# A change to a kernel

A Trainium2 kernel in raw Bass. Each change is traced through the code before it is run; then its result is given, and at the end why.

## The inputs

From the reference program:

~~~python
kernel_name = 'mk_gnn_preln_d4_gnn_r16_9c8155'
~~~

The reference program's inputs, by name, type and shape:

~~~text
x: float32 [3125, 64]
src: int32 [100000]
dst: int32 [100000]
edge_attr_64: float32 [100000, 64]
L0_gnn_W: float32 [8, 64, 64]
L0_gnn_a: float32 [8, 128, 1]
L0_gnn_merge_kernel: float32 [512, 64]
L1_gnn_w1_l: float32 [64, 64]
L1_gnn_b1: float32 [64]
L1_gnn_w1_r: float32 [64, 64]
L1_gnn_w2_l: float32 [64, 64]
L1_gnn_b2: float32 [64]
L1_gnn_w2_r: float32 [64, 64]
L2_gnn_W: float32 [64, 128]
L2_gnn_b: float32 [64]
L3_gnn_W_att: float32 [64, 512]
L3_gnn_att_src: float32 [8, 64]
L3_gnn_att_dst: float32 [8, 64]
L3_gnn_bias_att: float32 [64]
L3_gnn_W1: float32 [64, 128]
L3_gnn_b1: float32 [128]
L3_gnn_W2: float32 [128, 64]
L3_gnn_b2: float32 [64]
L3_gnn_ln1_g: float32 [64]
L3_gnn_ln1_b: float32 [64]
L3_gnn_ln2_g: float32 [64]
L3_gnn_ln2_b: float32 [64]
~~~

## The kernel

This version passes the check below. Parts that the changes do not touch are left out, as marked.

~~~python
import math
from contextlib import ExitStack
import concourse.bass as bass
from concourse import mybir
from concourse.bass import OrderedEngineSet
F32 = mybir.dt.float32
BF16 = mybir.dt.bfloat16
F16 = mybir.dt.float16
I32 = mybir.dt.int32
ALU = mybir.AluOpType
ACT = mybir.ActivationFunctionType
AX = mybir.AxisListType
N, E, F, H = 3125, 100000, 64, 8
P = 125
W = N // P
T = 4
U = 8
G = E // (P * T)
ROWS = 100
EACH = E // ROWS
HALVES = EACH // (P * T)
# ... lines 22 to 24 left out
KV = G + V - 1
# ... lines 26 to 31 left out
WIDE = 112
# ... lines 33 to 38 left out
RING = 12
# ... lines 40 to 42 left out
NW = W * BLK // J
# ... lines 44 to 46 left out
GROUP = 4
# ... lines 48 to 53 left out
WIDEST = 7
PAIR = 2
IN_BANK = 4
# ... lines 57 to 59 left out
PART = 64
NP = -(-TILES // PART)
RING3 = 320
R3 = F + 1 + H
# ... lines 64 to 68 left out
        self.eng, self.sem, self.n = eng, sem, 0
# ... lines 70 to 74 left out
    last = steps // u - 1
# ... lines 76 to 84 left out
    with nc.Fori(1, last, 1, engines=OrderedEngineSet([eng.engine]), hint_back_edge=True) as q:
# ... lines 86 to 89 left out
def over(ap, shape):
    return ap.to_broadcast(list(shape))
# ... lines 92 to 104 left out
class Scope:
# ... lines 106 to 109 left out
    def sb(self, name, shape, dt=F32):
        return self.stack.enter_context(self.nc.sbuf_tensor(f"{self.tag}_{name}", shape, dt))
    def ps(self, name, shape=(128, 512)):
        return self.stack.enter_context(self.nc.psum_tensor(f"{self.tag}_{name}", list(shape), F32))
    def sem(self, name):
        return self.shared.take()
    def sems(self, name, n):
        return [self.sem(f"{name}{i}") for i in range(n)]
    def pool_dma_sems(self, name, n):
        return [self.stack.enter_context(self.nc.semaphore(f"{self.tag}_{name}{i}")) for i in range(n)]
# ... lines 120 to 122 left out
        last = v.tensor_copy(table[32 * i:32 * i + 1, :], windows[32 * i:32 * i + 1, i * each:(i + 1) * each])
# ... lines 124 to 126 left out
        self.nc, self.engine, self.kind, self.words, self.count, self.last = nc, engine, kind, words, count, -1
    def window(self, k):
        assert k == self.last + 1
        self.last = k
# ... lines 131 to 145 left out
def norm_scratch(s):
    s.mean, s.var, s.root = s.sb("mean", [P, W]), s.sb("var", [P, W]), s.sb("root", [P, W])
    s.cen, s.sq = s.sb("cen", [P, W, F]), s.sb("sq", [P, W, F])
    s.var_ready, s.root_ready, s.norms = s.sem("var_ready"), s.sem("root_ready"), 0
def layer_norm(nc, own, s, x, y, relu=True):
    v = nc.vector
    own(v.tensor_reduce(s.mean[:, :], x, AX.X, ALU.add))
    own(v.tensor_scalar(s.mean[:, :], s.mean[:, :], 1.0 / F, None, ALU.mult))
    own(v.tensor_tensor(s.cen[:, :, :], x, over(s.mean[:, :].unsqueeze(2), (P, W, F)), ALU.subtract))
# ... lines 155 to 160 stand in the diff
    own(v.tensor_tensor(s.mean[:, :], s.root[:, :], s.root[:, :], ALU.mult))
# ... lines 162 to 170 stand in the diff
def set_up(nc, m, io):
    with ExitStack() as stack:
        s = Scope(nc, stack, "setup", m.shared)
        loaded, made, iota_made = s.sem("loaded"), s.sem("made"), s.sem("iota_made")
        ints = s.sb("ints", [P, P], I32)
# ... lines 176 to 216 left out
def order_edges(nc, m):
    with ExitStack() as stack:
        s = Scope(nc, stack, "order", m.shared)
        finish, done = s.sb("finish", [ROWS, HALVES]), s.sb("done", [ROWS, HALVES, KV])
# ... lines 221 to 231 left out
        own_sem, to_pe, from_pe = s.sem("dve_step"), s.sem("operands_ready"), s.sem("sums_ready")
        ps = s.ps("sums")
# ... lines 234 to 236 left out
        def _(dve):
            own = Own(dve, own_sem)
# ... lines 239 to 279 left out
        def _(act):
            for i in range(T):
                act.wait_ge(codes_ready, i + 1)
                nc.scalar.activation(t.src_code[:, i, :], code_ps[i][0:P, 0:KV], ACT.Copy).then_inc(codes_copied, 1)
# ... lines 284 to 306 left out
class Count:
# ... lines 308 to 315 left out
        self.ps = [s.ps(f"count_ps{i}", (128, 2, 512)) for i in range(2)]
# ... lines 317 to 322 left out
    def sp(self, sp):
        nc, m = self.nc, self.m
        def store(q, j, place):
# ... lines 326 to 328 left out
            for lo, hi in ((0, WIDE), (WIDE, P)):
                sp.dma_start(row[lo:hi, :], self.sum[j % DEEP][lo:hi, :, :].rearrange("p a c -> p (a c)")).then_inc(self.sum_out[j % DEEP], 16)
# ... lines 331 to 335 left out
    def values(self, table, k, n, count=UV):
# ... lines 337 to 340 left out
    def dve(self, dve):
        nc, m, v = self.nc, self.m, self.nc.vector
        def add(q, j):
            k, b = UV * q + j, j % 2
            dve.wait_ge(self.count_ready, k + 1)
            if early(q, j, 1):
                v.tensor_copy(self.sum[0][:, :, :], self.ps[0][0:P, :, 0:CW // 2]).then_inc(self.sum_ready, 1)
# ... lines 348 to 366 left out
    def act(self, act):
        nc, m = self.nc, self.m
        def step(q, j):
            k, b = UV * q + j, j % 2
            for t in range(T):
                last = nc.scalar.activation(self.off[b][:, t, :], m.node_iota[:, :], ACT.Abs,
                                            bias=m.fine.src_code[:, t, bass.ds(k, 1)])
            last.then_inc(self.off_ready, 1)
            if not early(q, j, 2):
                act.wait_ge(self.count_ready, k - 1)
            act.wait_ge(self.off_ready, k + 1)
            nc.scalar.activation(self.src_hot[b][:, :, :], self.off[b][:, :, :], ACT.Relu, scale=-1.0,
                                 bias=m.ones[0:P, 0:1]).then_inc(self.src_hot_ready, 1)
        rounds(nc, act, step, None, KV, UV)
# ... lines 381 to 395 left out
class Tables:
    def __init__(self, nc, s, m):
# ... lines 398 to 400 left out
        self.vec, self.h_turned = s.sb("vec", [F, 2 * H]), m.arena[0:F, used:used + N]
        self.score_rows = m.arena[0:H, used + N:used + 3 * N].rearrange("h (a n) -> h a n", a=2)
        self.ps_t = [s.ps(f"turned{i}") for i in range(2)]
        self.ps_v, self.ps_s = s.ps("vec_ps"), s.ps("score_ps")
        self.own_sem = s.sem("dve_step")
        self.h_ready, self.turned, self.copied = s.sem("h_ready"), s.sem("turned"), s.sem("copied")
        self.vec_ready, self.vec_copied = s.sem("vec_ready"), s.sem("vec_copied")
        self.scores_ready, self.rows_ready, self.rows_copied = s.sem("scores_ready"), s.sem("rows_ready"), s.sem("rows_copied")
        self.written = s.sem("written")
        self.chunks = (W + 3) // 4
    def write(self, block, count):
        nc, m, s = self.nc, self.m, self.s
        @block.vector
        def _(dve):
            own = Own(dve, self.own_sem)
            v = nc.vector
            layer_norm(nc, own, s, m.x[:, :, :], m.h[:, :, :])
            v.memset(s.mean[:, 0:1], 0.0).then_inc(self.h_ready, 1)
            dve.wait_ge(self.vec_ready, 1)
            v.tensor_copy(self.vec[:, :], self.ps_v[0:F, 0:2 * H]).then_inc(self.vec_copied, 1)
            dve.wait_ge(self.scores_ready, 1)
# ... lines 422 to 475 left out
def attend(nc, m, tag):
    blocks = [(p, w0, n) for p in range(0, H, PAIR) for w0, n in BLOCKS]
    steps = [(b, w) for b in range(len(blocks)) for w in range(W)]
    with ExitStack() as stack:
        s = Scope(nc, stack, tag, m.shared)
        size, used = WIDEST * P, 0
        z, near, raw, laid = [], [], [], []
# ... lines 483 to 490 left out
        inv = s.sb("inv", [P, PAIR, WIDEST])
# ... lines 492 to 495 left out
        h_ready, laid_out, added, bent, raised = (s.sem(n) for n in ("h_ready", "laid_out", "added", "bent", "raised"))
# ... lines 497 to 508 left out
        def _(sp):
            def load_near(b):
                p, w0, n = blocks[b]
# ... lines 512 to 516 left out
            def load_raw(k):
                b, w = steps[k]
                p, w0, n = blocks[b]
# ... lines 520 to 532 left out
        def _(pool):
# ... lines 534 to 538 left out
            def gather(b):
                p, w0, n = blocks[b]
# ... lines 541 to 559 left out
        def _(dve):
            v = nc.vector
            def add(k):
# ... lines 563 to 567 left out
                rows = near_rows(b)
# ... lines 569 to 573 left out
            def weigh(k):
# ... lines 575 to 577 left out
                for c in range(2):
                    lo, hi = per * c * P, min(per * (c + 1), n) * P
# ... lines 580 to 642 left out
        def _(pe):
# ... lines 644 to 656 left out
            def add_up(k):
# ... lines 658 to 662 left out
                for c in range(-(-n // IN_BANK)):
                    lo, hi = c * IN_BANK * P, min((c + 1) * IN_BANK, n) * P
# ... lines 665 to 680 left out
            pe.wait_ge(h_ready, 1)
# ... lines 682 to 692 left out
        self.chunks = [(w, min(AT_ONCE, W - w)) for w in range(0, W, AT_ONCE)]
# ... lines 694 to 703 left out
        self.sb = [arena[:, i, :, :] for i in range(HELD)]
# ... lines 705 to 710 left out
        for lo, hi in ((0, WIDE), (WIDE, P)):
# ... lines 712 to 714 left out
def count_sum(nc, m, tag, turn_no, with_tiles=False):
    held = m.held
    order = range(held.first[turn_no], held.first[turn_no] + held.per)
    chunks = [held.chunks[held.order[x]] for x in order]
    with ExitStack() as stack:
# ... lines 720 to 722 left out
        ps = [s.ps(f"ps{i}") for i in range(2)]
        turned_ps = [s.ps(f"turned_ps{i}") for i in range(2)]
        h_ready, sums_ready, sums_copied, turned, done = (
            s.sem(n) for n in ("h_ready", "sums_ready", "sums_copied", "turned", "done"))
# ... lines 727 to 742 left out
        def _(dve):
            nc.vector.memset(h_one[:, :, F:F + 1], 1.0)
            nc.vector.tensor_copy(h_one[:, :, 0:F], m.h[:, :, :]).then_inc(h_ready, 1)
            for c, (w, n) in enumerate(chunks):
# ... lines 747 to 752 left out
                dve.wait_ge(turned, c + 1)
                nc.vector.tensor_copy(m.acc[:, w:w + n, 0:F + 1], turned_ps[c % 2][0:P, 0:n * (F + 1)].rearrange(
                    "p (w f) -> p w f", f=F + 1)).then_inc(done, 1)
        @block.scalar
        def _(act):
            for c, (w, n) in enumerate(chunks):
                act.wait_ge(sums_ready, c + 1)
                if c >= 2:
                    act.wait_ge(turned, c - 1)
                nc.scalar.activation(sums[c % 2][:, 0:n * P], ps[c % 2][0:F + 1, 0:n * P], ACT.Copy).then_inc(sums_copied, 1)
        @block.tensor
        def _(pe):
            def turn(c):
                w, n = chunks[c]
                pe.wait_ge(sums_copied, c + 1)
                if c >= 2:
                    pe.wait_ge(done, c - 1)
# ... lines 770 to 772 left out
                last.then_inc(turned, 1)
            pe.wait_ge(h_ready, 1)
# ... lines 775 to 792 left out
class Tiles:
# ... lines 794 to 797 left out
        self.bounds, self.last = s.sb("bounds", [TILE, W - 1]), s.sb("last_of_tile", [TILE, TB])
        self.flags, self.finish = s.sb("flags", [TILE, TB, W - 1]), s.sb("finish", [TILE, TB])
        self.index_i, self.index = s.sb("index_i", [TILE, TB], I32), s.sb("index", [TILE, TB])
        self.done = [s.sb(f"done{b}", [TILE, KT]) for b in range(TB)]
        self.tile_f, self.window_f = s.sb("tile_f", [TILE, KT]), s.sb("window_f", [TILE, KT])
        self.src_ps = s.ps("src_ps", (128, 2, 512))
        self.ps = s.ps("tiles_ps", (128, 2, 512))
# ... lines 805 to 808 left out
    def gpsimd(self, pool):
        g = self.nc.gpsimd
        g.memset(self.src_i[:, :, :], 0).then_inc(self.cleared, 1)
        g.memset(self.dst_i[:, :, :], -1).then_inc(self.cleared, 1)
        g.iota(self.index_i[:, :], pattern=[[TILE, TB]], base=0, channel_multiplier=1).then_inc(self.cleared, 1)
# ... lines 814 to 826 left out
        own = Own(dve, self.step)
        self.own = own
# ... lines 829 to 856 left out
        v, m, own = self.nc.vector, self.m, self.own
# ... lines 858 to 877 left out
    def relate(self, dve):
# ... lines 879 to 882 left out
        self.own(v.scalar_tensor_tensor(rel, window, -float(P), self.ps[:, :, 0:KT // 2], ALU.mult, ALU.add))
def tile_sum(nc, m, tag, edge_attr):
    rounds_n, batches = -(-STEPS2 // U), (TILES + U - 1) // U
    with ExitStack() as stack:
        s = Scope(nc, stack, tag, m.shared)
        rows = s.sb("rows", [TILE, RING, U, F])
        attr = s.sb("attr", [TILE, RING, U, F])
        hot = [s.sb(f"hot{i}", [TILE, U, P]) for i in range(4)]
        sum_ps = [s.ps(f"sum_ps{i}") for i in range(4)]
        hot_ready, msg_ready, sums_ready, acc_ready, zeroed = (
            s.sem(n) for n in ("hot_ready", "msg_ready", "sums_ready", "acc_ready", "zeroed"))
# ... lines 894 to 899 stand in the diff
        def steps_of(r):
            return range(U * r, min(U * r + U, STEPS2))
        def finished(b):
            return b - RING + 4
        @block.sync
        def _(sp):
            for b in range(batches):
                if b == RING:
                    windows3.load(sp)
                if b == 4 * RING:
                    windows3.fill(sp)
# ... lines 911 to 913 left out
                whole = n if b + 1 < batches else n - 1
                first = b * U * TILE
                sp.dma_start(attr[:, b % RING, 0:whole, :], edge_attr[first:first + whole * TILE, :].rearrange(
                    "(t e) f -> e t f", e=TILE)).then_inc(attr_in[b % RING], 16)
                if whole < n:
# ... lines 919 to 927 stand in the diff
                    k = U * b + t
                    pool.indirect_dma_start(rows[:, b % RING, t, :], None, m.hidden_rows[:, :],
                                            bass.IndirectOffsetOnAxis(ap=m.tile_src[:, k:k + 1], axis=0)
                                            ).then_inc(rows_in[b % RING], 16)
        @block.vector
        def _(dve):
            v, unpack = nc.vector, Unpack(nc, nc.vector, mybir.EngineType.DVE, m.tile_words, W)
            def one_hot(r):
                if r >= 4:
                    dve.wait_ge(sums_ready, r - 3)
                v.tensor_tensor(hot[r % 4][:, :, :], over(m.tile_rel[:, U * r:U * r + U].unsqueeze(2), (TILE, U, P)),
                                over(m.node_row[:, :].unsqueeze(1), (TILE, U, P)), ALU.is_equal).then_inc(hot_ready, 1)
            def messages(b):
                dve.wait_ge(rows_in[b % RING], m.rows_base[b % RING] + 16 * U * (b // RING) + 16 * tiles_of(b))
                dve.wait_ge(attr_in[b % RING], 16 * (b // RING + 1) + (16 if b + 1 == batches else 0))
                v.tensor_tensor(rows[:, b % RING, :, :], rows[:, b % RING, :, :], attr[:, b % RING, :, :],
                                ALU.mult).then_inc(msg_ready, 1)
            def accumulate(r):
                dve.wait_ge(sums_ready, r + 1)
                for k in steps_of(r):
                    window = unpack.window(k)
                    if k:
                        dve.wait_ge(acc_ready, k)
                    here, j = m.acc[:, bass.ds(window, 1), 0:F], k - U * r
                    v.tensor_tensor(here, here, sum_ps[r % 4][0:P, j * F:(j + 1) * F].unsqueeze(1),
                                    ALU.add).then_inc(acc_ready, 1)
# ... lines 954 to 959 stand in the diff
                if r == 20:
                    windows3.select(dve)
                if r == 24:
                    windows3.relate(dve)
                if r + 1 < rounds_n:
                    one_hot(r + 1)
                if r + 1 < batches:
                    messages(r + 1)
                accumulate(r)
# ... lines 969 to 974 stand in the diff
                if r == 21:
                    windows3.pick_keys(pe)
                pe.wait_ge(hot_ready, r + 1)
                if r < batches:
# ... lines 979 to 981 left out
                flat = rows[:, :, :, :].rearrange("p b t f -> p (b t) f")
                for k in steps_of(r):
                    j, place = k - U * r, unpack.place(k, unpack.window(k), U * RING)
                    last = nc.tensor.matmul(sum_ps[r % 4][0:P, j * F:(j + 1) * F], hot[r % 4][:, j, :],
                                            flat[:, bass.ds(place, 1), :].rearrange("p a f -> p (a f)"),
# ... lines 987 to 990 left out
class Dense:
    def __init__(self, nc, s, m, ps_t, ps_o, tag):
        self.nc, self.m, self.ps_t, self.ps_o = nc, m, ps_t, ps_o
        self.turned_sb = s.sb(f"{tag}_sb", [128, W * P])
        self.ready, self.turned = s.sem(f"{tag}_in_ready"), s.sem(f"{tag}_turned")
        self.copied, self.out_ready = s.sem(f"{tag}_copied"), s.sem(f"{tag}_out")
        self.chunks = (W + 3) // 4
    def pe_turn(self, pe, cat, width):
        pe.wait_ge(self.ready, 1)
        for c in range(self.chunks):
            if c >= 2:
                pe.wait_ge(self.copied, c - 1)
            for w in range(4 * c, min(4 * c + 4, W)):
                o = (w % 4) * P
                last = self.nc.tensor.transpose(self.ps_t[c % 2][0:width, o:o + P], cat[:, w, 0:width], self.m.ident[0:P, 0:P])
            last.then_inc(self.turned, 1)
    def pe_out(self, pe, width, weight):
        pe.wait_ge(self.copied, self.chunks)
        for w in range(W):
            last = self.nc.tensor.matmul(self.ps_o[w // 8][0:P, (w % 8) * F:(w % 8 + 1) * F],
                                         self.turned_sb[0:width, w * P:(w + 1) * P], weight, start=True, stop=True)
        last.then_inc(self.out_ready, 1)
    def act(self, act, width):
        for c in range(self.chunks):
            act.wait_ge(self.turned, c + 1)
            n = P * (min(4 * c + 4, W) - 4 * c)
            self.nc.scalar.activation(self.turned_sb[0:width, 4 * c * P:4 * c * P + n], self.ps_t[c % 2][0:width, 0:n],
                                      ACT.Copy).then_inc(self.copied, 1)
    def banks(self):
        for b in range(4):
            n = min(8, W - 8 * b)
            yield 8 * b, n, self.ps_o[b][0:P, 0:n * F].rearrange("p (w f) -> p w f", f=F)
def finish_layer0(nc, m):
    with ExitStack() as stack:
        s = Scope(nc, stack, "l0end", m.shared)
        norm_scratch(s)
        own_sem = s.sem("dve_step")
        block = stack.enter_context(nc.Block())
        @block.vector
        def _(dve):
            own, v = Own(dve, own_sem), nc.vector
            own(v.scalar_tensor_tensor(m.gathered[:, :, :], m.gathered[:, :, :], 0.2, m.gathered[:, :, :], ALU.mult, ALU.max))
            own(v.tensor_tensor(m.x[:, :, :], m.x[:, :, :], m.gathered[:, :, :], ALU.add))
            layer_norm(nc, own, s, m.x[:, :, :], m.h[:, :, :])
        @block.scalar
        def _(act):
            norm_root(nc, act, s, 1)
        @block.sync
        def _(sp):
            for x in range(EARLY):
                m.held.load(sp, x)
def finish_mean(nc, m, tag, weight, bias, kind):
    with ExitStack() as stack:
# ... lines 1044 to 1092 stand in the diff
    own(v.tensor_copy(out, out_i))
    own(v.scalar_tensor_tensor(rest, out, -float(n), x, ALU.mult, ALU.add))
    own(v.scalar_tensor_tensor(out, rest, float(n), out, ALU.is_ge, ALU.add))
    own(v.scalar_tensor_tensor(out, rest, 0.0, out, ALU.is_ge, ALU.add))
    own(v.tensor_scalar(out, out, -1.0, None, ALU.add))
class Windows3:
# ... lines 1099 to 1105 left out
        self.bounds, self.last = s.sb("w3_bounds", [TILE, NW - 1]), s.sb("w3_last", [TILE, TB])
        self.flags, self.finish = s.sb("w3_flags", [TILE, TB, NW - 1]), s.sb("w3_finish", [TILE, TB])
        self.done = s.sb("w3_done", [TILE, TB, KJ])
# ... lines 1109 to 1117 left out
        self.ps, self.small = s.ps("w3_ps", (128, 2, 512)), s.ps("w3_small")
# ... lines 1119 to 1123 left out
    def gpsimd(self, pool):
        g = self.nc.gpsimd
        g.memset(self.dst_i[:, :, :], -1).then_inc(self.cleared, 1)
        g.memset(self.m.first_tile[:, :], 0).then_inc(self.cleared, 1)
        g.iota(self.index_i[:, :], pattern=[[TILE, TB]], base=0, channel_multiplier=1).then_inc(self.cleared, 1)
        g.iota(self.step_i[:, :], pattern=[[1, KJ]], base=0, channel_multiplier=0).then_inc(self.cleared, 1)
        g.iota(self.node_i[:, :], pattern=[[P, W]], base=0, channel_multiplier=1).then_inc(self.cleared, 1)
# ... lines 1131 to 1146 left out
    def fill(self, sp):
# ... lines 1148 to 1153 left out
        sp.dma_start(m.table3[N:N + BLK - P, :], self.zero[:, :]).then_inc(self.filled, 16)
# ... lines 1155 to 1162 left out
        own = Own(dve, self.step)
        self.own = own
# ... lines 1165 to 1204 left out
        v, m, own = self.nc.vector, self.m, self.own
# ... lines 1206 to 1221 left out
        before, inside = self.small[0:P, 64:64 + W], self.small[0:P, 128:128 + W]
# ... lines 1223 to 1239 left out
    def pick_keys(self, pe):
        nc = self.nc
        pe.wait_ge(self.to_pe, 2)
        for c in range(2):
            for b in range(TB):
                n = self.used(b)
                last = nc.tensor.matmul(self.ps[:, c, 0:KJ // 2], self.key[0:n, b, :],
                                        self.done[0:n, b, c * (KJ // 2):(c + 1) * (KJ // 2)],
                                        start=(b == 0), stop=(b == TB - 1))
        last.then_inc(self.from_pe, 1)
    def relate(self, dve):
        v = self.nc.vector
        dve.wait_ge(self.from_pe, 2)
        rel, window = (x.rearrange("p (c k) -> p c k", c=2) for x in (self.m.rel3[:, :], self.window_f[:, :]))
        self.own(v.scalar_tensor_tensor(rel, window, -float(J), self.ps[:, :, 0:KJ // 2], ALU.mult, ALU.add))
# ... lines 1255 to 1314 stand in the diff
                nc.scalar.activation(h_turned[:, 4 * c * P:4 * c * P + n], ps_t[c % 2][0:F, 0:n], ACT.Copy).then_inc(copied, 1)
# ... lines 1316 to 1337 stand in the diff
    groups = -(-STEPS3 // STEPS)
    with ExitStack() as stack:
        s = Scope(nc, stack, "l3", m.shared)
        rows = s.sb("rows", [TILE, RING3, R3])
        att = s.sb("att", [TILE, RING3, H])
# ... lines 1343 to 1347 left out
        of_values = m.values3[:, :, :].rearrange("p w c -> p (w c)")
# ... lines 1349 to 1351 left out
        near = spare[0:PART, :].rearrange("p (h e) -> p h e", h=H)
# ... lines 1353 to 1366 left out
        own_sem = s.sem("dve_step")
# ... lines 1368 to 1387 left out
        def _(sp):
# ... lines 1389 to 1407 left out
            sp.wait_ge(m.scattered, 16 * W)
# ... lines 1409 to 1422 left out
        def _(pool):
            nc.gpsimd.memset(key_i[2][:, :], -1).then_inc(keys_blank, 1)
            def tile_firsts(p, landed):
                n = part_tiles(p)
                pool.indirect_dma_start(tile_first[0:n, p, :], None, m.node_values[:, :],
                                        bass.IndirectOffsetOnAxis(ap=m.first_tile[0:n, p:p + 1], axis=0)).then_inc(landed, 16)
# ... lines 1429 to 1444 left out
        def _(dve):
            own, v = Own(dve, own_sem), nc.vector
            unpack = Unpack(nc, nc.vector, mybir.EngineType.DVE, m.words3, NW)
            def score(p):
# ... lines 1449 to 1481 left out
                v.tensor_copy(pack[N_, 3, :], over(key[N_, TILE - 1:TILE], (n, H))).then_inc(packed, 1)
            def join(p):
# ... lines 1484 to 1499 left out
                v.tensor_tensor(change[:, :], change[:, :], ends[:, 0:1], ALU.subtract).then_inc(change_ready, 1)
                own(v.tensor_copy(last_keys[:, 0:1], last_keys[:, n:n + 1]))
            def settle(p):
# ... lines 1503 to 1521 left out
                v.tensor_tensor(z[N_, :, :], z[N_, :, :], top[N_, :, :], ALU.subtract).then_inc(z_ready, 1)
            def build(g):
# ... lines 1524 to 1526 left out
                if o == 0:
                    ahead = min(HERE, KJ - STEPS * g)
                    v.tensor_tensor(here[:, 0:ahead, :], over(m.rel3[:, STEPS * g:STEPS * g + ahead].unsqueeze(2), (TILE, ahead, J)),
                                    over(m.window_iota[:, :].unsqueeze(1), (TILE, ahead, J)), ALU.is_equal).then_inc(here_ready, 1)
                    dve.wait_ge(here_ready, STEPS * g // HERE + 1)
                dve.wait_ge(step_ready, g + 1)
                v.tensor_tensor(hot[g % 3][:, 0:n, :, :], over(here[:, o:o + n, :].unsqueeze(2), (TILE, n, H, J)),
                                over(step_att[:, g % AHEAD, 0:n, :].unsqueeze(3), (TILE, n, H, J)), ALU.mult).then_inc(hot_ready, 1)
# ... lines 1535 to 1550 left out
            v.tensor_copy(select[:, :, :], over(m.ident[0:H, 0:H].unsqueeze(2), (H, H, J))).then_inc(select_ready, 1)
# ... lines 1552 to 1668 left out
def finish_layer3(nc, m, io, out):
    with ExitStack() as stack:
# ... lines 1671 to 1675 left out
        inv, less = s.sb("inv", [TILE, NW]), s.sb("less", [TILE, NW])
# ... lines 1677 to 1687 left out
        hidden = s.sb("hidden", [2 * F, W * P])
# ... lines 1689 to 1692 left out
        own_sem, blank, turned = s.sem("dve_step"), s.sem("blank"), s.sem("heads_turned")
# ... lines 1694 to 1700 left out
        ff_out, result_ready, written = s.sem("ff_out"), s.sem("result_ready"), s.sem("written")
        block = stack.enter_context(nc.Block())
        bias_att, b2, g1, c1, g2, c2 = (vectors[:, i * F:(i + 1) * F] for i in range(6))
        chunks = (W + 3) // 4
# ... lines 1705 to 1709 left out
        def _(dve):
            own, v = Own(dve, own_sem), nc.vector
            def divide(w):
                o = w * per
                here = m.acc[:, o:o + per, 0:F]
                v.tensor_tensor(here, here, over(inv[:, o:o + per].unsqueeze(2), (TILE, per, F)), ALU.mult).then_inc(acc_ready, 1)
            def by_head(ap, half):
                return ap.rearrange("f (b h a j) -> f b h a j", h=H // 2, a=2, j=J)[:, :, :, half, :]
            def add_back(g):
                w0, n = GROUP * g, len(blocks_of(g))
# ... lines 1720 to 1726 left out
            v.tensor_tensor(less[:, :], inv[:, :], m.loop3[:, :], ALU.mult).then_inc(less_ready, 1)
# ... lines 1728 to 1733 left out
            for w in range(W):
# ... lines 1735 to 1746 left out
                dve.wait_ge(turned, w + 1)
# ... lines 1748 to 1760 left out
            v.tensor_tensor(x1[:, :, :], x1[:, :, :], rowwise(c1), ALU.add).then_inc(dense1.ready, 1)
            dve.wait_ge(dense1.ready, 1)
# ... lines 1763 to 1772 left out
        def _(pool):
            nc.gpsimd.memset(own_turned[:, N:N + BLK - P], 0.0).then_inc(blank, 1)
        @block.tensor
        def _(pe):
            def turn(w):
# ... lines 1778 to 1783 left out
                last.then_inc(turned, 1)
# ... lines 1785 to 1822 left out
            pe.wait_ge(dense1.copied, chunks)
# ... lines 1824 to 1830 left out
            pe.wait_ge(ff_ready, chunks)
# ... lines 1832 to 1836 left out
        def _(act):
            act.wait_ge(less_out, 1)
            nc.scalar.activation(less_turned[:, :, :], ps_h[0][0:NW // 2, 0:2 * TILE].rearrange("w (a c) -> w a c", a=2),
                                 ACT.Copy).then_inc(less_copied, 1)
            for g in range(groups):
# ... lines 1842 to 1845 left out
                nc.scalar.activation(heads_sb[g % 2][:, 0:n], ps_h[g % 2][0:F, 0:n], ACT.Copy).then_inc(heads_copied, 1)
# ... lines 1847 to 1849 left out
            for c in range(chunks):
                act.wait_ge(ff_psum, c + 1)
                n = P * (min(4 * c + 4, W) - 4 * c)
                nc.scalar.activation(hidden[:, 4 * c * P:4 * c * P + n], ps_h[c % 2][:, 0:n], ACT.Relu,
                                     bias=ff1_b[:, 0:1]).then_inc(ff_ready, 1)
            norm_root(nc, act, s, 2)
        @block.sync
        def _(sp):
            sp.dma_start(h[:, :, :], m.table3[0:N, :].rearrange("(w p) c -> p w c", p=P)[:, :, 0:F]).then_inc(base_in, 16)
            sp.dma_start(vectors[:, :], io["rows"][3:9, :].rearrange("a n -> (a n)").partition_broadcast(P)).then_inc(base_in, 16)
            sp.dma_start(own_turned[:, 0:N], m.turned3[:, :]).then_inc(own_in, 16)
# ... lines 1861 to 1877 left out
            sp.dma_start(out.rearrange("(w p) f -> p w f", p=P), x1[:, :, :]).then_inc(written, 16)
            sp.wait_ge(written, 16)
class Memory:
    pass
def program(nc, io, out):
    m = Memory()
    with ExitStack() as stack:
        def sb(name, shape, dt=F32):
            return stack.enter_context(nc.sbuf_tensor(name, shape, dt))
        def ints(name, shape):
            return sb(name, shape, I32)
        m.ident, m.ones, m.upto = (sb(n, [128, 128]) for n in ("ident", "ones", "upto"))
# ... lines 1890 to 1893 left out
        m.first_edge, m.first_tile = ints("first_edge", [P, W]), ints("first_tile", [PART, NP])
        m.found_index, m.values3 = ints("found_index", [NW // 2, 2, J]), sb("values3", [P, W, 2 * H])
# ... lines 1896 to 1898 left out
        m.scattered = stack.enter_context(nc.semaphore("scattered"))
# ... lines 1900 to 1903 left out
        m.score_rows, m.table3 = dram("score_rows", (2, H, N)), dram("table3", (N + BLK - P, R3))
        m.x_rows, m.turned3, m.weights3 = dram("x_rows", (N, F)), dram("turned3", (F, N)), dram("weights3", (NW, TILE))
        m.hidden_rows, m.node_values = dram("hidden_rows", (N, F)), dram("node_values", (N, 2 * H))
        m.node_loop, m.found_rows = dram("node_loop", (W * BLK, H)), dram("found_rows", (W * BLK,), I32)
        m.firsts, m.reference = dram("firsts", (E_PAD + N, 2 * H)), dram("reference", (E_PAD + 1, H))
        m.shared = SharedSems(nc, stack, 48)
        with ExitStack() as first:
            def first_sb(name, shape, dt=F32):
                return first.enter_context(nc.sbuf_tensor(name, shape, dt))
            m.x, m.h = first_sb("x", [P, W, F]), first_sb("h", [P, W, F])
            m.wt3, m.at3 = first_sb("wt3", [F, HF]), first_sb("at3", [F, 2 * H])
            m.sage1, m.sage2, m.edge_w = (first_sb(n, [2 * F, F]) for n in ("sage1", "sage2", "edge_w"))
            m.rows = first_sb("rows", [P, 3 * F])
# ... lines 1917 to 1922 stand in the diff
                m.arena = held.enter_context(nc.sbuf_tensor("arena", [128, HELD * AT_ONCE * V // W * CW], F32))
                m.held = Counts(nc, held, m)
                with ExitStack() as layer0:
                    def layer0_sb(name, shape, dt=F32):
                        return layer0.enter_context(nc.sbuf_tensor(name, shape, dt))
# ... lines 1928 to 1931 left out
                    with ExitStack() as early:
                        def early_sb(name, shape, dt=F32):
                            return early.enter_context(nc.sbuf_tensor(name, shape, dt))
# ... lines 1935 to 1955 left out
        m.acc = stack.enter_context(nc.sbuf_tensor("acc3", [TILE, NW, F + 1], F32))
        attend3(nc, m)
        finish_layer3(nc, m, io, out)
def kernel(**inputs):
# ... lines 1960 to 1963 left out
    a0, w0 = a["L0_gnn_a"], a["L0_gnn_W"]
# ... lines 1965 to 1990 left out
~~~

## The check

Each version is built for the chip and then run in the instruction-level simulator with its race detector on. The run must end, and the outputs must be finite and agree with the reference within bounds. A version can fail by a data race, a semaphore race, a deadlock, NaN or inf, wrong values, a read of memory that it has not written, or a refusal by the build. The simulator fills memory that was never written with NaN and refuses most reads of bytes that still belong to an earlier tile. The race detector takes semaphore waits and drains, with what follows from them, as order. Queue order serves between TensorE's matmuls and transposes, except in the row-tile case below; on another engine it does not order a compute instruction's write after an earlier compute instruction's read, whatever the distance. It also counts as data races, when nothing orders them, two engines on one PSUM bank and 32-partition quadrant, reads included; two matmuls from different row tiles of one tiling mode into one bank and quadrant; and two Pool instructions in which different Q7 cores both read or both write the same 16 partitions, the cores being counted from each operand's start partition. A wait on an engine's compute instruction covers its earlier compute instructions. Most reads of SBUF or PSUM bytes last written under another tensor's name are refused, padding included.

## Change 1, to the kernel above

~~~diff
--- before.py
+++ after.py
@@ -155,6 +155,12 @@
     own(v.tensor_tensor(s.sq[:, :, :], s.cen[:, :, :], s.cen[:, :, :], ALU.mult))
     own(v.tensor_reduce(s.var[:, :], s.sq[:, :, :], AX.X, ALU.add))
     v.tensor_scalar(s.var[:, :], s.var[:, :], 1.0 / F, 1e-5, ALU.mult, ALU.add).then_inc(s.var_ready, 1)
+    norm_factor(nc, own, s)
+    own(v.tensor_tensor(y, s.cen[:, :, :], over(s.var[:, :].unsqueeze(2), (P, W, F)), ALU.mult))
+    if relu:
+        own(v.tensor_scalar(y, y, 0.0, None, ALU.max))
+def norm_factor(nc, own, s):
+    v = nc.vector
     s.norms += 1
     own.eng.wait_ge(s.root_ready, s.norms)
     own(v.reciprocal(s.root[:, :], s.root[:, :]))
@@ -162,9 +168,6 @@
     own(v.tensor_tensor(s.var[:, :], s.var[:, :], s.mean[:, :], ALU.mult))
     own(v.tensor_scalar(s.var[:, :], s.var[:, :], -0.5, 1.5, ALU.mult, ALU.add))
     own(v.tensor_tensor(s.var[:, :], s.var[:, :], s.root[:, :], ALU.mult))
-    own(v.tensor_tensor(y, s.cen[:, :, :], over(s.var[:, :].unsqueeze(2), (P, W, F)), ALU.mult))
-    if relu:
-        own(v.tensor_scalar(y, y, 0.0, None, ALU.max))
 def norm_root(nc, act, s, n):
     act.wait_ge(s.var_ready, n)
     nc.scalar.activation(s.root[:, :], s.var[:, :], ACT.Sqrt).then_inc(s.root_ready, 1)
@@ -894,6 +897,7 @@
         attr_in = s.sems("attr_in", RING)
         rows_in = m.rows_in
         windows3 = Windows3(nc, s, m)
+        vec_ps, vec_ready = s.ps("vec_ps"), s.sem("vec_ready")
         block = stack.enter_context(nc.Block())
         def tiles_of(b):
             return min(U, TILES - U * b)
@@ -919,9 +923,11 @@
                     sp.dma_start(attr[0:LAST, b % RING, whole, :], edge_attr[E - LAST:E, :]).then_inc(attr_in[b % RING], 16)
         @block.gpsimd
         def _(pool):
-            nc.gpsimd.memset(m.acc[:, :, 0:F], 0.0).then_inc(zeroed, 1)
-            windows3.gpsimd(pool)
             for b in range(batches):
+                if b == 1:
+                    nc.gpsimd.memset(m.acc[:, :, 0:F], 0.0).then_inc(zeroed, 1)
+                if b == 2:
+                    windows3.gpsimd(pool)
                 if b >= RING:
                     pool.wait_ge(sums_ready, finished(b))
                 for t in range(tiles_of(b)):
@@ -954,6 +960,8 @@
             one_hot(0)
             messages(0)
             dve.wait_ge(zeroed, 1)
+            dve.wait_ge(vec_ready, 1)
+            v.tensor_copy(m.vec3[:, :], vec_ps[0:F, 0:2 * H])
             for r in range(rounds_n):
                 if r == 16:
                     windows3.find_finish(dve)
@@ -969,6 +977,12 @@
         @block.tensor
         def _(pe):
             unpack = Unpack(nc, nc.tensor, mybir.EngineType.PE, m.tile_words, W)
+            for a in range(2):
+                for h in range(H):
+                    c = a * H + h
+                    last = nc.tensor.matmul(vec_ps[0:F, c:c + 1], m.wt3[:, h * F:(h + 1) * F], m.at3[:, c:c + 1],
+                                            start=True, stop=True)
+            last.then_inc(vec_ready, 1)
             for r in range(rounds_n):
                 if r == 17:
                     windows3.count_finished(pe)
@@ -1044,49 +1058,102 @@
         s = Scope(nc, stack, tag, m.shared)
         norm_scratch(s)
         cat = s.sb("cat", [P, W, 2 * F])
+        turned_sb = s.sb("turned_sb", [2 * F, W * P])
         inv = s.sb("inv", [P, W])
         ps_t = [s.ps(f"ps_t{i}") for i in range(2)]
         ps_o = [s.ps(f"ps_o{i}") for i in range(4)]
-        dense = Dense(nc, s, m, ps_t, ps_o, "dense")
-        own_sem, rows_ready, written = s.sem("dve_step"), s.sem("rows_ready"), s.sem("written")
+        own_sem, means_in, h_in = s.sem("dve_step"), s.sem("means_in"), s.sem("h_in")
+        turned, copied, out_ready = s.sem("turned"), s.sem("copied"), s.sem("out_ready")
+        cen_ready, sq_ready, h_out, written = s.sem("cen_ready"), s.sem("sq_ready"), s.sem("h_out"), s.sem("written")
         block = stack.enter_context(nc.Block())
+        normed = kind != "hidden"
+        banks = [(w, min(8, W - w)) for w in range(0, W, 8)]
+        chunks = (W + 3) // 4
         @block.vector
         def _(dve):
             own, v = Own(dve, own_sem), nc.vector
+            def variance(i):
+                w, n = banks[i]
+                dve.wait_ge(sq_ready, i + 1)
+                own(v.tensor_reduce(s.var[:, w:w + n], s.sq[:, w:w + n, :], AX.X, ALU.add))
             if kind == "hidden":
                 own(v.tensor_copy(m.degree[:, :], m.acc[:, :, F]))
             own(v.tensor_scalar(inv[:, :], m.degree[:, :], 1.0, None, ALU.max))
             own(v.reciprocal(inv[:, :], inv[:, :]))
-            own(v.tensor_tensor(cat[:, :, 0:F], m.acc[:, :, 0:F], over(inv[:, :].unsqueeze(2), (P, W, F)), ALU.mult))
-            v.tensor_copy(cat[:, :, F:2 * F], m.h[:, :, :]).then_inc(dense.ready, 1)
-            dve.wait_ge(dense.out_ready, 1)
-            for w0, n, out in dense.banks():
-                b = over(bias.unsqueeze(1), (P, n, F))
-                if kind == "hidden":
-                    own(v.tensor_tensor(m.h[:, w0:w0 + n, :], out, b, ALU.add))
+            for w, n in banks:
+                v.tensor_tensor(cat[:, w:w + n, 0:F], m.acc[:, w:w + n, 0:F], over(inv[:, w:w + n].unsqueeze(2), (P, n, F)),
+                                ALU.mult).then_inc(means_in, 1)
+            if normed:
+                own(v.tensor_tensor(m.x[:, :, :], m.x[:, :, :], over(bias.unsqueeze(1), (P, W, F)), ALU.add))
+            for i, (w, n) in enumerate(banks):
+                dve.wait_ge(out_ready, i + 1)
+                out = ps_o[i][0:P, 0:n * F].rearrange("p (w f) -> p w f", f=F)
+                if normed:
+                    x, cen, mean = m.x[:, w:w + n, :], s.cen[:, w:w + n, :], s.mean[:, w:w + n]
+                    own(v.tensor_tensor(x, x, out, ALU.add))
+                    own(v.tensor_reduce(mean, x, AX.X, ALU.add))
+                    own(v.tensor_scalar(mean, mean, 1.0 / F, None, ALU.mult))
+                    v.tensor_tensor(cen, x, over(mean.unsqueeze(2), (P, n, F)), ALU.subtract).then_inc(cen_ready, 1)
+                    if i:
+                        variance(i - 1)
                 else:
-                    own(v.tensor_tensor(cat[:, w0:w0 + n, 0:F], out, b, ALU.add))
-                    own(v.tensor_tensor(m.x[:, w0:w0 + n, :], m.x[:, w0:w0 + n, :], cat[:, w0:w0 + n, 0:F], ALU.add))
-            if kind == "hidden":
-                own(v.tensor_scalar(m.h[:, :, :], m.h[:, :, :], 0.0, None, ALU.max))
-            if kind == "last":
-                layer_norm(nc, own, s, m.x[:, :, :], m.h[:, :, :])
-            v.memset(inv[:, :], 0.0).then_inc(rows_ready, 1)
+                    own(v.tensor_tensor(m.h[:, w:w + n, :], out, over(bias.unsqueeze(1), (P, n, F)), ALU.add))
+                    own(v.tensor_scalar(m.h[:, w:w + n, :], m.h[:, w:w + n, :], 0.0, None, ALU.max))
+            if normed:
+                variance(len(banks) - 1)
+                v.tensor_scalar(s.var[:, :], s.var[:, :], 1.0 / F, 1e-5, ALU.mult, ALU.add).then_inc(s.var_ready, 1)
+                norm_factor(nc, own, s)
+                for w, n in banks:
+                    h = m.h[:, w:w + n, :]
+                    own(v.tensor_tensor(h, s.cen[:, w:w + n, :], over(s.var[:, w:w + n].unsqueeze(2), (P, n, F)), ALU.mult))
+                    v.tensor_scalar(h, h, 0.0, None, ALU.max).then_inc(h_out, 1)
         @block.tensor
         def _(pe):
-            dense.pe_turn(pe, cat, 2 * F)
-            dense.pe_out(pe, 2 * F, weight)
+            for c in range(chunks + 2):
+                if c >= 2:
+                    pe.wait_ge(copied, c - 1)
+                if c < chunks:
+                    pe.wait_ge(means_in, c // 2 + 1)
+                    pe.wait_ge(h_in, c // 2 + 1)
+                    for w in range(4 * c, min(4 * c + 4, W)):
+                        o = (w % 4) * P
+                        last = nc.tensor.transpose(ps_t[c % 2][0:2 * F, o:o + P], cat[:, w, :], m.ident[0:P, 0:P])
+                    last.then_inc(turned, 1)
+                if c >= 2:
+                    done = min(4 * (c - 2) + 4, W)
+                    for w in range(4 * (c - 2), done):
+                        last = nc.tensor.matmul(ps_o[w // 8][0:P, (w % 8) * F:(w % 8 + 1) * F],
+                                                turned_sb[:, w * P:(w + 1) * P], weight, start=True, stop=True)
+                    if done % 8 == 0 or done == W:
+                        last.then_inc(out_ready, 1)
         @block.scalar
         def _(act):
-            dense.act(act, 2 * F)
-            if kind == "last":
+            def square(i):
+                w, n = banks[i]
+                act.wait_ge(cen_ready, i + 1)
+                nc.scalar.activation(s.sq[:, w:w + n, :], s.cen[:, w:w + n, :], ACT.Square).then_inc(sq_ready, 1)
+            for w, n in banks:
+                nc.scalar.activation(cat[:, w:w + n, F:2 * F], m.h[:, w:w + n, :], ACT.Copy).then_inc(h_in, 1)
+            for c in range(chunks):
+                act.wait_ge(turned, c + 1)
+                n = P * (min(4 * c + 4, W) - 4 * c)
+                nc.scalar.activation(turned_sb[:, 4 * c * P:4 * c * P + n], ps_t[c % 2][0:2 * F, 0:n],
+                                     ACT.Copy).then_inc(copied, 1)
+                if normed and c >= 5:
+                    square(c - 5)
+            if normed:
+                for i in range(chunks - 5, len(banks)):
+                    square(i)
                 norm_root(nc, act, s, 1)
         if kind == "last":
             @block.sync
             def _(sp):
-                sp.wait_ge(rows_ready, 1)
-                sp.dma_start(m.hidden_rows[:, :].rearrange("(w p) c -> p w c", p=P), m.h[:, :, :]).then_inc(written, 16)
-                sp.wait_ge(written, 16)
+                stored = m.hidden_rows[:, :].rearrange("(w p) c -> p w c", p=P)
+                for i, (w, n) in enumerate(banks):
+                    sp.wait_ge(h_out, i + 1)
+                    for lo, hi in ((0, WIDE), (WIDE, P)):
+                        sp.dma_start(stored[lo:hi, w:w + n, :], m.h[lo:hi, w:w + n, :]).then_inc(written, 16)
+                sp.wait_ge(written, 32 * len(banks))
 def floor_div(v, own, out, out_i, x, rest, n):
     own(v.tensor_scalar(out, x, 1.0 / n, None, ALU.mult))
     own(v.tensor_copy(out_i, out))
@@ -1255,60 +1322,50 @@
 def tables3(nc, m):
     with ExitStack() as stack:
         s = Scope(nc, stack, "l3tab", m.shared)
-        norm_scratch(s)
         h_turned = s.sb("h_turned", [F, N])
-        vec = s.sb("vec", [F, 2 * H])
         rows = s.sb("rows", [P, W, R3])
         loop = s.sb("loop", [BLK, W, H])
         ps_t = [s.ps(f"turned{i}") for i in range(2)]
-        ps_v, ps_s = s.ps("vec_ps"), s.ps("score_ps")
-        own_sem, h_ready, turned, copied = s.sem("dve_step"), s.sem("h_ready"), s.sem("turned"), s.sem("copied")
-        vec_ready, vec_copied, scores_ready = s.sem("vec_ready"), s.sem("vec_copied"), s.sem("scores_ready")
+        ps_s = [s.ps(f"score_ps{i}") for i in range(4)]
+        own_sem, turned, copied, scores_ready = s.sem("dve_step"), s.sem("turned"), s.sem("copied"), s.sem("scores_ready")
         rows_ready, values_ready, written = s.sem("rows_ready"), s.sem("values_ready"), s.sem("written")
         block = stack.enter_context(nc.Block())
+        banks = [(w, min(8, W - w)) for w in range(0, W, 8)]
         chunks = (W + 3) // 4
         @block.vector
         def _(dve):
             own, v = Own(dve, own_sem), nc.vector
-            layer_norm(nc, own, s, m.x[:, :, :], m.h[:, :, :])
-            v.tensor_copy(rows[:, :, 0:F], m.h[:, :, :]).then_inc(h_ready, 1)
+            own(v.tensor_copy(rows[:, :, 0:F], m.h[:, :, :]))
             own(v.memset(rows[:, :, F:F + 1], 1.0))
             own(v.memset(loop[:, :, :], 0.0))
-            dve.wait_ge(vec_ready, 1)
-            v.tensor_copy(vec[:, :], ps_v[0:F, 0:2 * H]).then_inc(vec_copied, 1)
-            dve.wait_ge(scores_ready, 1)
-            both = ps_s[0:P, 0:W * 2 * H].rearrange("p (w a h) -> p w a h", a=2, h=H)
-            near, own_loop = m.values3[:, :, 0:H], m.values3[:, :, H:2 * H]
-            v.tensor_copy(rows[:, :, F + 1:R3], both[:, :, 0, :]).then_inc(rows_ready, 1)
-            own(v.tensor_copy(near, both[:, :, 1, :]))
-            own(v.tensor_tensor(own_loop, near, both[:, :, 0, :], ALU.add))
-            own(v.scalar_tensor_tensor(own_loop, own_loop, 0.2, own_loop, ALU.mult, ALU.max))
-            v.tensor_copy(loop[0:P, :, :], own_loop).then_inc(values_ready, 1)
+            for i, (w, n) in enumerate(banks):
+                dve.wait_ge(scores_ready, i + 1)
+                both = ps_s[i][0:P, 0:n * 2 * H].rearrange("p (w a h) -> p w a h", a=2, h=H)
+                near, own_loop = m.values3[:, w:w + n, 0:H], m.values3[:, w:w + n, H:2 * H]
+                v.tensor_copy(rows[:, w:w + n, F + 1:R3], both[:, :, 0, :]).then_inc(rows_ready, 1)
+                own(v.tensor_copy(near, both[:, :, 1, :]))
+                own(v.tensor_tensor(own_loop, near, both[:, :, 0, :], ALU.add))
+                own(v.scalar_tensor_tensor(own_loop, own_loop, 0.2, own_loop, ALU.mult, ALU.max))
+                v.tensor_copy(loop[0:P, w:w + n, :], own_loop).then_inc(values_ready, 1)
         @block.tensor
         def _(pe):
-            for a in range(2):
-                for h in range(H):
-                    c = a * H + h
-                    last = nc.tensor.matmul(ps_v[0:F, c:c + 1], m.wt3[:, h * F:(h + 1) * F], m.at3[:, c:c + 1],
-                                            start=True, stop=True)
-            last.then_inc(vec_ready, 1)
-            pe.wait_ge(h_ready, 1)
-            for c in range(chunks):
+            for c in range(chunks + 2):
                 if c >= 2:
                     pe.wait_ge(copied, c - 1)
-                for w in range(4 * c, min(4 * c + 4, W)):
-                    o = (w % 4) * P
-                    last = nc.tensor.transpose(ps_t[c % 2][0:F, o:o + P], m.h[:, w, :], m.ident[0:P, 0:P])
-                last.then_inc(turned, 1)
-            pe.wait_ge(vec_copied, 1)
-            pe.wait_ge(copied, chunks)
-            for w in range(W):
-                last = nc.tensor.matmul(ps_s[0:P, w * 2 * H:(w + 1) * 2 * H], h_turned[:, w * P:(w + 1) * P], vec[:, :],
-                                        start=True, stop=True)
-            last.then_inc(scores_ready, 1)
+                if c < chunks:
+                    for w in range(4 * c, min(4 * c + 4, W)):
+                        o = (w % 4) * P
+                        last = nc.tensor.transpose(ps_t[c % 2][0:F, o:o + P], m.h[:, w, :], m.ident[0:P, 0:P])
+                    last.then_inc(turned, 1)
+                if c >= 2:
+                    done = min(4 * (c - 2) + 4, W)
+                    for w in range(4 * (c - 2), done):
+                        last = nc.tensor.matmul(ps_s[w // 8][0:P, (w % 8) * 2 * H:(w % 8 + 1) * 2 * H],
+                                                h_turned[:, w * P:(w + 1) * P], m.vec3[:, :], start=True, stop=True)
+                    if done % 8 == 0 or done == W:
+                        last.then_inc(scores_ready, 1)
         @block.scalar
         def _(act):
-            norm_root(nc, act, s, 1)
             for c in range(chunks):
                 act.wait_ge(turned, c + 1)
                 n = P * (min(4 * c + 4, W) - 4 * c)
@@ -1316,22 +1373,25 @@
         @block.sync
         def _(sp):
             sp.dma_start(m.x_rows.rearrange("(w p) f -> p w f", p=P), m.x[:, :, :]).then_inc(written, 16)
-            sp.wait_ge(rows_ready, 1)
-            for lo, hi in ((0, WIDE), (WIDE, P)):
-                sp.dma_start(m.table3[0:N, :].rearrange("(w p) c -> p w c", p=P)[lo:hi, :, :], rows[lo:hi, :, :]).then_inc(written, 16)
-            sp.wait_ge(values_ready, 1)
+            table = m.table3[0:N, :].rearrange("(w p) c -> p w c", p=P)
+            for i, (w, n) in enumerate(banks):
+                sp.wait_ge(rows_ready, i + 1)
+                for lo, hi in ((0, WIDE), (WIDE, P)):
+                    sp.dma_start(table[lo:hi, w:w + n, :], rows[lo:hi, w:w + n, :]).then_inc(written, 16)
+            sp.wait_ge(values_ready, len(banks))
             for lo, hi in ((0, WIDE), (WIDE, P)):
                 sp.dma_start(m.node_values[:, :].rearrange("(w p) c -> p w c", p=P)[lo:hi, :, :], m.values3[lo:hi, :, :]).then_inc(written, 16)
             sp.dma_start(m.node_loop[:, :].rearrange("(w p) h -> p w h", p=BLK), loop[:, :, :]).then_inc(written, 16)
             sp.wait_ge(copied, chunks)
             sp.dma_start(m.turned3[:, :], h_turned[:, :]).then_inc(written, 16)
-            sp.wait_ge(written, 112)
+            sp.wait_ge(written, 16 * (5 + 2 * len(banks)))
         @block.gpsimd
         def _(pool):
-            pool.wait_ge(values_ready, 1)
-            for w in range(W):
-                pool.indirect_dma_start(m.firsts[:, :], bass.IndirectOffsetOnAxis(ap=m.first_edge[:, w:w + 1], axis=0),
-                                        m.values3[:, w, :], None).then_inc(m.scattered, 16)
+            for i, (lo, n) in enumerate(banks):
+                pool.wait_ge(values_ready, i + 1)
+                for w in range(lo, lo + n):
+                    pool.indirect_dma_start(m.firsts[:, :], bass.IndirectOffsetOnAxis(ap=m.first_edge[:, w:w + 1], axis=0),
+                                            m.values3[:, w, :], None).then_inc(m.scattered, 16)
 def part_tiles(p):
     return min(PART, TILES - PART * p)
 def attend3(nc, m):
@@ -1917,6 +1977,7 @@
             m.tile_iota, m.node_row, m.step_iota = (first_sb(n, [TILE, k]) for n, k in (
                 ("tile_iota", KT), ("node_row", P), ("step_iota", KV)))
             m.sums = first_sb("sums", [P, W, F + 1])
+            m.vec3 = first_sb("vec3", [F, 2 * H])
             m.tile_rel = first.enter_context(nc.sbuf_tensor("tile_rel", [TILE, KT], F32))
             m.tile_words = first.enter_context(nc.sbuf_tensor("tile_words", [97, KT // 4], I32))
             with ExitStack() as held:
~~~

### Trace

1. The diff, hunk by hunk.
   - layer_norm: the middle moves into `norm_factor` (s.root, s.mean, s.var); the multiply and ReLU stay in layer_norm.
   - tile_sum setup: PSUM `vec_ps` and semaphore `vec_ready`.
   - tile_sum Pool: the memset of m.acc moves to b == 1 and `windows3.gpsimd` to b == 2.
   - tile_sum DVE and PE: 16 matmuls fill `vec_ps`, which DVE copies to `m.vec3`.
   - finish_mean: rewritten by banks of 8 windows. Semaphores are means_in, h_in, turned, copied, out_ready, cen_ready, sq_ready and h_out; `kind != "hidden"` now normalises.
   - tables3: layer_norm and vec are removed, scores go to four PSUM tensors, stores and scatters go by bank.
   - program: `m.vec3` [64, 16] in the `first` scope.

2. layer_norm. `norm_factor` ends with `own(... s.var * s.root)`, and the `y` multiply follows it, so the sequence of instructions is the old one. `s.norms += 1` still precedes the wait on root_ready. Unchanged.

3. tile_sum PSUM. sum_ps takes 4 banks, Windows3 takes `w3_ps` (128, 2, 512), which is 2, and `w3_small`, which is 1. vec_ps makes 8. The Trainium skill gives 8 banks of 2 KiB per partition, so the printed allocations exactly fit. Any further PSUM tensor held across this scope would be in left-out lines.

4. tile_sum PE and DVE. PE issues 16 matmuls with no wait before them, each with K = 64, one output column and start=True. The skill's PSUM page says that a `first_mm` matmul clears bits over the bank, not data, so earlier columns survive, and none is accumulated on. All use partitions 0-63 and one row tile. `last.then_inc(vec_ready, 1)` covers all 16. DVE waits for it before `v.tensor_copy(m.vec3[:, :], vec_ps[0:F, 0:2 * H])`. Nobody writes vec_ps again, so no bank conflict follows.
   Is the copy ordered with readers in tables3? It carries no increment, but `accumulate` later waits `acc_ready, k` on later DVE instructions, which covers earlier ones. The readers are two blocks on. Ordered.
   Are wt3 and at3 loaded by now? Both are `first` tensors and their load is in left-out lines; the printed lines show no late writer.

5. tile_sum Pool. b = 0 issues 8 gathers without a wait. b = 1 first does the memset of m.acc, b = 2 does the Windows3 clears; Pool's first wait, on sums_ready, is at b = 12.
   Could DVE wait for zeroed while Pool waits for DVE? messages(0) needs rows_in[0] from b = 0 and zeroed from b = 1; both come before any Pool wait printed. Closed.
   m.acc is touched by DVE only after `dve.wait_ge(zeroed, 1)`. Windows3's own users start at SP b == RING and DVE r == 16; the cleared increments are the same ones, only later, and still precede Pool's first wait on sums_ready. The memsets and iotas start at partition 0, so the core-to-partition mapping does not shift.

6. finish_mean, cat. W = 25 gives banks (0,8), (8,8), (16,8), (24,1) and 7 chunks. DVE writes cat columns 0:F with means_in, ACT writes F:2F with h_in. PE chunk c waits for c // 2 + 1 of both: c = 0, 1 need 1; c = 4, 5 need 3; c = 6 (window 24) needs 4. Each chunk lies inside its bank. `inv` is behind `own`.

7. finish_mean, PE and ACT. At c = 2 PE waits copied 1, transposes chunk 2 into ps_t[0], which chunk 0 has left, then multiplies windows 0-3. At c = 5 it waits copied 4 and multiplies chunk 3. At c = 8 it waits copied 7 and multiplies window 24. `done` runs 4, 8, 12, 16, 20, 24, 25, so out_ready reaches 1, 2, 3, 4 after banks 0 to 3. DVE reads ps_o[i] only after i + 1, when PE writes only later banks. No PSUM overlap.

8. Deadlock between `square` and the chunk loop? ACT at c = 5 has posted copied 6, then waits cen_ready 1. That needs out_ready 1 (PE c = 3, copied 2). Free. At c = 6 ACT waits turned 7 (PE c = 6, copied 5), posts copied 7, then square(1) needs cen_ready 2 from out_ready 2 (PE c = 5). DVE reaches cen of bank 1 before variance(0), so it does not wait on itself. cen of bank 2 follows variance(0), which needs sq_ready 1, already posted. The tail runs square(2) and square(3), since chunks - 5 = 2. variance(3) needs sq_ready 4. No cycle.

9. finish_mean, data order. cen is written by DVE, read by ACT after cen_ready, and read again by DVE in the final multiply after sq_ready 4, which follows from ACT's waits. norm_factor overwrites s.mean, which the cen subtractions read: the same chain orders that write after those reads. s.var is fully written by four `own` reductions before its in-place scaling; root_ready orders norm_factor after the scaling and after ACT's Sqrt. norm_root waits var_ready 1.
   For "hidden", DVE overwrites m.h bank i after out_ready i + 1; PE had waited h_in i + 1, so ACT's read of that bank is done. For the others m.h is written after out_ready 4.
   Operands: one PSUM input per tensor_tensor, and Square reads and writes SBUF.

10. finish_mean, values. The bias is added to m.x first, then out: the same sum. The old tables3 normalised m.x with ReLU into m.h; now the non-hidden kinds do so. A kind neither "hidden" nor "last" therefore leaves m.h normalised, as tables3 now expects. "last" already did. SP waits h_out i + 1 and stores 2 x 4 DMAs; 8 x 16 = 128 = 32 x 4.

11. tables3. PE transposes m.h, finished in the earlier block, with the same pipelining as step 7. Scores of bank i go to ps_s[i], 8 x 16 = 128 columns; 2 + 4 = 6 banks. h_turned windows are read only after their copied count. m.vec3 was wholly written under its own name in step 4.
   DVE reads ps_s[i] after scores_ready i + 1. rows columns 0:F and F are behind `own`, so rows_ready i + 1 covers the full 73-column rows that SP stores. values3 of bank i is complete at values_ready i + 1, and Pool's 8, 8, 8, 1 scatters read only that bank while DVE writes others. scattered still totals 16 x 25.
   Does `written` match? x_rows 1, table3 8, node_values 2, node_loop 1, turned3 1: 13 = 5 + 8. It does.

12. Space and semaphores. vec3 adds 64 bytes per partition; turned_sb replaces Dense's buffer of equal size, tables3 shrinks. The total cannot be formed. finish_mean takes 2 + 10 = 12 of the 48 shared semaphores; tile_sum gains one, with printed takes of 5 + 12 besides Windows3's.

13. Weighing. No printed line yields a fault. The riskiest new access is DVE's in-flight reuse of cen and mean beside ACT's squares, closed by `dve.wait_ge(sq_ready, i + 1)`. What remains is in left-out lines: when wt3 and at3 are loaded, and the exact PSUM fit. The forecast is a pass.

Verdict before the run: it passes the check (chance of passing: 86 in 100).

### Result

The version passed the check. It also gave the right result on a Trainium2 chip.

## Why change 1 passed

A near version read memory that it had not written, or went out of bounds:

~~~text
RuntimeError: Attempt to read data for sbuf tensor l1b_end_root (id: 124) accessed memory that's potentially conflicting with
  - l1b_h_one (line 111, 
~~~

From that version to this one:

~~~diff
--- before.py
+++ after.py
@@ -156,5 +156,4 @@
     own(v.tensor_reduce(s.var[:, :], s.sq[:, :, :], AX.X, ALU.add))
     v.tensor_scalar(s.var[:, :], s.var[:, :], 1.0 / F, 1e-5, ALU.mult, ALU.add).then_inc(s.var_ready, 1)
-    s.norms += 1
     norm_factor(nc, own, s)
     own(v.tensor_tensor(y, s.cen[:, :, :], over(s.var[:, :].unsqueeze(2), (P, W, F)), ALU.mult))
@@ -163,4 +162,5 @@
 def norm_factor(nc, own, s):
     v = nc.vector
+    s.norms += 1
     own.eng.wait_ge(s.root_ready, s.norms)
     own(v.reciprocal(s.root[:, :], s.root[:, :]))
~~~

The easiest place to break is the wait threshold in `norm_factor`, now called from two places. `norm_scratch` sets `s.norms` to 0. In `finish_mean` DVE calls `norm_factor` directly, without `layer_norm`. With `s.norms += 1` inside `norm_factor`, the next line is `own.eng.wait_ge(s.root_ready, 1)`, so `v.reciprocal(s.root[:, :], s.root[:, :])` runs only after ACT's Sqrt has written `s.root` and incremented `root_ready`.

The near version keeps the increment in `layer_norm`. There `finish_mean` waits for `root_ready` to reach 0, which holds at once, and the reciprocal can read `root` before the Sqrt writes it. The message names `l1b_end_root` and, as the conflicting tensor, `l1b_h_one`: the bytes still belonged to an earlier tensor. That the reader is the reciprocal is likely, since the message names no instruction. Calls through `layer_norm` waited correctly in both versions, because each counted one before the wait.

The rule comes from the code and the check: a wait orders a read after a write only if its threshold needs the writer's increment or one that covers it, such as that of a later compute instruction of the same engine, and most reads of bytes last written under another name are refused. ACT runs one `norm_root(nc, act, s, 1)`, so one increment and a threshold of 1 match.

The trace in hindsight. Step 9 decided it: "root_ready orders norm_factor after the scaling and after ACT's Sqrt" is true, with a threshold of 0 + 1 = 1 in `finish_mean`. The step did not count that threshold; step 2 placed the increment only for `layer_norm`. Step 13 ranked the `cen` and `mean` accesses above it. The result settles the doubts about the PSUM fit of 8 banks in step 3 and about wt3 and at3 being loaded in step 4, both of which rested on left-out lines, as did the reliance on `own` in steps 6, 9 and 11.

To carry over. When part of a helper is split off and called from a new place, follow any Python counter that sets a semaphore threshold along each call path, and check that each wait's value needs the increment of the producer.
